# A change to a kernel

A Trainium2 kernel in raw Bass. Each change is traced through the code before it is run; then its result is given, and at the end why.

## The inputs

The reference program's inputs, by name, type and shape:

~~~text
L0_attn_resid: float32 [2, 1024, 128]
L0_attn_norm_w: float32 [128]
L0_attn_skip_w: float32 [256, 128]
L0_attn_in_w: float32 [256, 128]
L0_attn_conv_w: float32 [256, 1, 4]
L0_attn_conv_b: float32 [256]
L0_attn_Wd1: float32 [64, 256]
L0_attn_Wd2_w: float32 [256, 64]
L0_attn_Wd2_b: float32 [256]
L0_attn_WB: float32 [16, 256]
L0_attn_WC: float32 [16, 256]
L0_attn_A_log: float32 [256, 16]
L0_attn_W_D: float32 [256]
L0_attn_out_w: float32 [128, 256]
L0_ffn_Wqkv: float32 [6, 128, 3072]
L0_ffn_q_scale: float32 [6, 64]
L0_ffn_k_scale: float32 [6, 64]
L0_ffn_Wo: float32 [6, 1024, 128]
L0_ffn_ln_g: float32 [6, 128]
L0_ffn_ln_b: float32 [6, 128]
L0_ffn_W1: float32 [6, 128, 682]
L0_ffn_b1: float32 [6, 682]
L0_ffn_W2: float32 [6, 341, 128]
L0_ffn_b2: float32 [6, 128]
L0_c: float32 [2, 128]
L0_wmod: float32 [128, 768]
~~~

## The kernel

This version passes the check below. Parts that the changes do not touch are left out, as marked.

~~~python
from contextlib import ExitStack
import numpy as np
import concourse.bass as bass
from concourse import mybir
F32 = mybir.dt.float32
BF16 = mybir.dt.bfloat16
ALU = mybir.AluOpType
ACT = mybir.ActivationFunctionType
AX = mybir.AxisListType
P = 128
B, L, D = 2, 1024, 128
T = B * L
TILES = T // P
CH = 512
NCH = T // CH
E, N, DDELTA, DCONV = 256, 16, 64, 4
HALVES = E // P
EPS = 1e-5
DEPTH, HEADS, DH, WIN = 6, 16, 64, 32
INNER = HEADS * DH
PAIRS = HEADS // 2
STEP = 256
PHASE = PAIRS * L // STEP
NSTEPS = PHASE * B * 6
# ... lines 25 to 28 left out
PAD = WIN
# ... lines 30 to 32 left out
def wait(eng, sem, value):
    if isinstance(value, int) and value <= 0:
        return
    eng.wait_ge(sem, value)
def load_set(nc, act, k):
    act.add_instruction(mybir.InstLoadActFuncSet(name=nc.get_next_instruction_name(), act_func_set_id=k))
def bcast_last(ap, n):
    return ap.unsqueeze(len(ap.shape)).to_broadcast(list(ap.shape) + [n])
def mamba_block(nc, d, keep):
    with ExitStack() as ctx:
# ... lines 43 to 46 left out
        XT, XRES, XS, MOD, ident, ones, epsc = (keep[k] for k in ("XT", "XRES", "XS", "MOD", "ident", "ones", "epsc"))
        W, QKS, QK4, TC, TS, MASKB, identb = (keep[k] for k in ("W", "QKS", "QK4", "TC", "TS", "MASKB", "identb"))
        ps = keep["ps"]
# ... lines 50 to 52 left out
        XC = sb("XC", [P, HALVES, T])
# ... lines 54 to 65 left out
        cols = sb("cols", [P, HALVES, 3])
# ... lines 67 to 73 left out
        HC = [scr[:, 8, :], scr[:, 9, :]]
        AEP = ps[:, 0:2, :].rearrange("p a b -> p (a b)")
        B_rows = nc.dram_tensor("B_rows", (N, T), F32).ap()
# ... lines 77 to 116 left out
        def _(sp):
# ... lines 118 to 121 left out
            for dst, src in ((norm_w[:], d["norm_w"]), (w_in[:], d["in_wT"]), (w_tap[:], d["conv_rows"]),
                             (w_skip[:], d["skip_wT"])):
                sp.dma_start(dst, src).then_inc(ld_in, 16)
            for dst, src in ((cols[:], d["cols"]), (w_cat[:], d["w_cat"]), (w_d2[:], d["Wd2T"]),
                             (a_log[:], d["A_log"]), (w_out[:], d["out_wT"])):
                sp.dma_start(dst, src).then_inc(ld_w, 16)
            sp.dma_start(QKS[:], d["qks"]).then_inc(ld_qks, 16)
            sp.dma_start(MASK, d["mask"]).then_inc(ld_mask, 16)
            def fetch(b, n, k):
                src = B_rows[bass.ds(n, 1), b * L:(b + 1) * L].to_broadcast([P, L])
                sp.dma_start(BQ[k], src).then_inc(b_in[k], 16)
# ... lines 133 to 144 left out
            for t in range(3):
                sp.dma_start(W[:, :, t, :], d["Wqkv"][0, :, t * INNER:(t + 1) * INNER]
# ... lines 147 to 167 left out
        def _(pe):
            def turn(c):
                pe.wait_ge(ld_x[c], 16)
                wait(pe, s_xt, c - 1)
                for k in range(CH // P):
                    mm = nc.tensor.transpose(ps[:, c % 2, k * P:(k + 1) * P], x_in[:, c * 4 + k, :], ident[:])
                mm.then_inc(s_xtp, 1)
# ... lines 175 to 186 left out
            def conv(c, h, bank):
                pe.wait_ge(xn, c + 1)
                for tap in range(DCONV):
                    mm = nc.tensor.matmul(ps[:, bank, :], w_tap[:, tap, h * P:(h + 1) * P], xn_cols(c, tap),
                                          start=(tap == 0), stop=(tap == DCONV - 1))
                mm.then_inc(conv_ps, 1)
# ... lines 193 to 195 left out
            def cat(c, bank):
                pe.wait_ge(xc, 2 * c + 2)
                for h in range(HALVES):
                    mm = nc.tensor.matmul(ps[0:DDELTA + 2 * N, bank, :], w_cat[:, h, :], chunk(XC[:, h, :], c),
                                          start=(h == 0), stop=(h == HALVES - 1))
                mm.then_inc(cat_ps, 1)
# ... lines 202 to 213 left out
            for j in range(6):
                mm = nc.tensor.matmul(ps[:, 7, j * B:(j + 1) * B], w_mod[:, j * D:(j + 1) * D], cT[:],
                                      start=True, stop=True)
            mm.then_inc(s_mod, 1)
# ... lines 218 to 269 left out
            def spread(b, n):
                wait(pe, hc, (b * N + n) * HALVES)
                row = ident[DDELTA:DDELTA + 2 * N, DDELTA + N + n:DDELTA + N + n + 1].to_broadcast([2 * N, P])
                for k in range(2):
                    mm = nc.tensor.matmul(ps[:, 2 + k, :], row,
                                          MID[DDELTA:DDELTA + 2 * N, b * L + k * CH:b * L + (k + 1) * CH],
                                          start=True, stop=True)
                mm.then_inc(c_ps, 1)
            def state(b, n, h, first=False, last=False):
# ... lines 279 to 281 left out
                for k in range(2):
                    mm = nc.tensor.matmul(ps[:, 4 + 2 * h + k, :], ident[:], HC[h][:, k * CH:(k + 1) * CH],
                                          start=first, stop=last, skip_group_check=True)
                mm.then_inc(yacc, 1)
# ... lines 286 to 301 left out
            def out(c):
                pe.wait_ge(y_g, max(4, 2 * c + 2))
                for h in range(HALVES):
                    mm = nc.tensor.matmul(ps[:, c, :], w_out[:, h, :], chunk(XC[:, h, :], c),
                                          start=(h == 0), stop=(h == HALVES - 1))
                mm.then_inc(o_ps, 1)
# ... lines 308 to 328 left out
        def _(act):
            def turned(c):
                act.wait_ge(s_xtp, c + 1)
                nc.scalar.copy(chunk(XT, c), ps[:, c % 2, :]).then_inc(s_xt, 1)
# ... lines 333 to 335 left out
            def inverse(c):
# ... lines 337 to 339 left out
                nc.scalar.activation(RST[:, c, :], RST[:, c, :], ACT.Exp, scale=-0.5).then_inc(rstd, 1)
# ... lines 341 to 343 left out
            def level(c):
# ... lines 345 to 347 left out
                nc.scalar.activation(RMS[:, c, :], RMS[:, c, :], ACT.Exp, scale=-0.5).then_inc(r_rstd, 1)
            def silu(c, h, bank):
                act.wait_ge(conv_ps, 2 * c + h + 1)
                nc.scalar.activation(chunk(XC[:, h, :], c), ps[:, bank, :], ACT.Silu,
                                     bias=cols[:, h, 0:1]).then_inc(xc, 1)
# ... lines 353 to 355 left out
            def middle(c, bank):
                act.wait_ge(cat_ps, c + 1)
                nc.scalar.copy(chunk(MID, c), ps[0:DDELTA + 2 * N, bank, :]).then_inc(mid, 1)
            def soft(c, banks):
                for h in range(HALVES):
                    n = 2 * c + h
                    act.wait_ge(dl_ps, n + 1)
                    nc.scalar.activation(SOFT[:, n, :], ps[:, banks[h], :], ACT.Abs,
                                         bias=cols[:, h, 1:2]).then_inc(sp_abs, 1)
                act.wait_ge(sp_abs, 2 * c + 2)
                both = SOFT[:, 2 * c:2 * c + 2, :]
                nc.scalar.activation(both, both, ACT.Exp, scale=-1.0).then_inc(sp_exp, 1)
# ... lines 368 to 388 left out
            nc.scalar.activation(a_neg[:], a_log[:], ACT.Exp).then_inc(s_aexp, 1)
# ... lines 390 to 417 left out
            def decay(b, n, h):
                t = (b * N + n) * HALVES + h
                wait(act, scan, t)
                nc.scalar.activation(AEP, DL[:, h, b * L:(b + 1) * L], ACT.Exp,
                                     scale=a_neg[:, h, bass.ds(n, 1)]).then_inc(ae, 1)
# ... lines 423 to 433 left out
            def inverse2(c):
# ... lines 435 to 437 left out
                nc.scalar.activation(RST[:, c, :], RST[:, c, :], ACT.Exp, scale=-0.5).then_inc(rstd2, 1)
            def upper(c):
                act.wait_ge(z2, c + 1)
                nc.scalar.activation(XS[0:D // 2, c // 2, PAD + (c % 2) * CH:PAD + (c % 2 + 1) * CH],
                                     CEN[0:D // 2, c, :], ACT.Identity, bias=MOD[0:D // 2, 3, c // 2:c // 2 + 1],
                                     scale=MOD[0:D // 2, 4, c // 2:c // 2 + 1]).then_inc(xs_ready, 1)
# ... lines 444 to 456 left out
        def _(dve):
# ... lines 458 to 460 left out
            def scaled(c):
                dve.wait_ge(rstd, c + 1)
                dve.wait_ge(sq, c + 1)
                nc.vector.tensor_tensor(CEN[:, c, :], CEN[:, c, :], RST[:, c, :], ALU.mult).then_inc(z, 1)
            def normed(c):
                dve.wait_ge(r_rstd, c + 1)
                dve.wait_ge(hh, c + 1)
                nc.vector.tensor_tensor(xn_cols(c), chunk(H1, c), RMS[:, c, :], ALU.mult).then_inc(xn, 1)
# ... lines 469 to 482 left out
            for i, j in enumerate((2, 5)):
                nc.vector.tensor_scalar(gtmp[:, i, 0, :], MOD[:, j, :], 0.0, 2.0, ALU.is_ge, ALU.mult).then_inc(s_modf, 1)
                nc.vector.scalar_tensor_tensor(gtmp[:, i, 1, :], MOD[:, j, :], -1.0, MOD[:, j, :],
                                               ALU.mult, ALU.max).then_inc(s_modf, 1)
# ... lines 487 to 489 left out
            for i, j in enumerate((2, 5)):
                nc.vector.scalar_tensor_tensor(MOD[:, j, :], gtmp[:, i, 0, :], -1.0, gtmp[:, i, 1, :],
                                               ALU.add, ALU.mult).then_inc(s_modf, 1)
            dve.wait_ge(s_aexp, 1)
            nc.vector.tensor_scalar(a_neg[:], a_neg[:], -1.0, None, ALU.mult).then_inc(s_aneg, 1)
            def relu(c, banks):
                for h in range(HALVES):
                    n = 2 * c + h
                    dve.wait_ge(sp_abs, n + 1)
                    nc.vector.tensor_scalar(chunk(DL[:, h, :], c), ps[:, banks[h], :], cols[:, h, 1:2], 0.0,
# ... lines 500 to 516 left out
            def do_scan(b, n, h):
# ... lines 518 to 521 left out
                nc.vector.tensor_tensor_scan(HS[h], AEP, DU[h], 0.0, ALU.mult, ALU.add).then_inc(scan, 1)
            def do_hc(b, n, h):
# ... lines 524 to 527 left out
                nc.vector.tensor_tensor(HC[h], HS[h], ps[:, 2:4, :].rearrange("p a b -> p (a b)"),
                                        ALU.mult).then_inc(hc, 1)
            for b in range(B):
# ... lines 531 to 542 left out
                for h in range(HALVES):
                    dve.wait_ge(yacc, (b + 1) * N * HALVES - 1 + h)
                    v = XC[:, h, b * L:(b + 1) * L]
                    nc.vector.scalar_tensor_tensor(v, v, cols[:, h, 2:3],
                                                   ps[:, 4 + 2 * h:6 + 2 * h, :].rearrange("p a b -> p (a b)"),
                                                   ALU.mult, ALU.add).then_inc(y_d, 1)
            def residual(c):
# ... lines 550 to 552 left out
                nc.vector.scalar_tensor_tensor(chunk(XRES, c), chunk(H1, c), modcol(2, c // 2), chunk(XT, c),
                                               ALU.mult, ALU.add).then_inc(x_new, 1)
# ... lines 555 to 560 left out
            def scaled2(c):
                dve.wait_ge(rstd2, c + 1)
                dve.wait_ge(sq2, c + 1)
                nc.vector.tensor_tensor(CEN[:, c, :], CEN[:, c, :], RST[:, c, :], ALU.mult).then_inc(z2, 1)
# ... lines 565 to 578 left out
        def _(pool):
            nc.gpsimd.memset(ident[:], 0.0).then_inc(s_id0, 1)
            pool.wait_ge(s_id0, 1)
            nc.gpsimd.affine_select(out=ident[:], in_=ident[:], compare_op=ALU.not_equal, fill=1.0, base=0,
# ... lines 583 to 586 left out
            nc.gpsimd.memset(XS[:, :, 0:PAD + 1], 0.0).then_inc(s_pads, 1)
            pool.wait_ge(ld_in, 64)
            nc.gpsimd.tensor_scalar(w_in[:], w_in[:], norm_w[:, 0:1], None, ALU.mult).then_inc(s_fold, 1)
            nc.gpsimd.tensor_scalar(w_skip[:], w_skip[:], norm_w[:, 0:1], None, ALU.mult).then_inc(s_taps, 1)
            pool.wait_ge(s_fold, 1)
            pool.wait_ge(s_pads, 2)
            nc.gpsimd.tensor_tensor(w_tap[:], w_tap[:], w_in[:].unsqueeze(1).to_broadcast([P, DCONV, E]),
                                    ALU.mult).then_inc(s_taps, 1)
            pool.wait_ge(s_modf, 2)
            for c in range(NCH):
                pool.wait_ge(z, c + 1)
                nc.gpsimd.tensor_scalar(chunk(H1, c), CEN[:, c, :], modcol(1, c // 2), modcol(0, c // 2),
                                        ALU.mult, ALU.add).then_inc(hh, 1)
            pool.wait_ge(ld_mask, 16)
            pool.wait_ge(s_id, 1)
            nc.gpsimd.tensor_copy(MASKB[:].rearrange("p f h c -> p (f h c)"), MASK).then_inc(s_half, 1)
            nc.gpsimd.tensor_copy(identb[:], ident[:])
# ... lines 604 to 606 left out
            def drives(c, h):
# ... lines 608 to 611 left out
                nc.gpsimd.tensor_tensor(u, DL[:, h, c * CH:(c + 1) * CH], XC[:, h, c * CH:(c + 1) * CH],
                                        ALU.mult).then_inc(u_done, 1)
            def scale_table(k):
# ... lines 615 to 618 left out
                nc.gpsimd.tensor_tensor(piece, piece, QK4[:].rearrange("p x h d -> p (x h d)"), ALU.mult).then_inc(tabs, 1)
            def drive(b, m, k, h):
# ... lines 621 to 624 left out
                nc.gpsimd.tensor_tensor(DU[h], U[:, h, b * L:(b + 1) * L], BQ[k], ALU.mult).then_inc(du, 1)
            def gate(c, h):
# ... lines 627 to 629 left out
                nc.gpsimd.tensor_tensor(v, v, chunk(SK[:, h, :], c), ALU.mult).then_inc(y_g, 1)
# ... lines 631 to 659 left out
            for c in range(NCH):
                pool.wait_ge(z2, c + 1)
                lo = PAD + 1 + (c % 2) * CH
                nc.gpsimd.tensor_scalar(XS[D // 2:D, c // 2, lo:lo + CH], CEN[D // 2:D, c, :],
                                        MOD[D // 2:D, 4, c // 2:c // 2 + 1], MOD[D // 2:D, 3, c // 2:c // 2 + 1],
                                        ALU.mult, ALU.add).then_inc(xs_ready, 1)
def transformer_block(nc, d, keep):
    with ExitStack() as ctx:
# ... lines 668 to 671 left out
        XT, XRES, XS, MOD, ident, ones, epsc = (keep[k] for k in ("XT", "XRES", "XS", "MOD", "ident", "ones", "epsc"))
        W, QKS, QK4, MASKB, identb = (keep[k] for k in ("W", "QKS", "QK4", "MASKB", "identb"))
        ps = keep["ps"]
        WO = sb("WO", [P, PAIRS, D])
# ... lines 676 to 678 left out
        TC = keep["TC"] + [sb("TC1", [P, L // P, 2 * P])]
        TS = keep["TS"] + [sb("TS1", [P, L // P, 2 * P])]
        lnb = sb("lnb", [P, 1])
        LEAST = sb("LEAST", [P, 8])
        QKT = sb("QKT", [P, 2, PAD + L])
        V = sb("V", [P, 16, 4, DH + 1])
        OT = sb("OT", [P, 2, PAIRS, CH])
        CEN = sb("CEN", [P, 2, CH])
        DEV = sb("DEV", [P, 2, CH])
        HID = sb("HID", [P, 2, 3, CH])
        SQ = sb("SQ", [P, 2, 8, DH])
        PC = sb("PC", [P, 2, 8, DH])
        PS = sb("PS", [P, 2, 8, DH])
        QK = sb("QK", [P, 2, 8, DH])
# ... lines 693 to 695 left out
        PR = sb("PR", [P, 2, 2, P])
        PT = sb("PT", [P, 2, 2, P])
        RC = sb("RC", [P, 2, 4])
        ON = sb("ON", [P, 2, 4, DH])
        OUT = OT[:].rearrange("p c k m -> p (c k m)")[:, 0:T].rearrange("p (n m) -> p n m", m=D)
# ... lines 701 to 705 left out
        (qk_ps, v_ps, sq, v_cp, ss, ssm, lns, rn, prods, rot, qk, qkT_ps, qkT, s_ps, mn, pr, pT_ps, pT, o_ps,
         rc, on, oT_ps, oT) = (sem("a_" + k) for k in (
             "qk_ps", "v_ps", "sq", "v_cp", "ss", "ssm", "lns", "rn", "prods", "rot", "qk", "qkT_ps", "qkT", "s_ps",
             "mn", "pr", "pT_ps", "pT", "o_ps", "rc", "on", "oT_ps", "oT"))
# ... lines 710 to 721 left out
        def x_cols(b, c):
            return XS[:, b, PAD + c * CH:PAD + (c + 1) * CH]
        def x_halves(b, c):
            lo = PAD + c * CH
# ... lines 726 to 730 left out
        def _(sp):
            def load_pair(l, i):
                sp.dma_start(W[:, i, :, :], qkv_dram[l, :, i]).then_inc(w_pair[i], 16)
# ... lines 734 to 736 left out
            def load_w1(l):
                sp.dma_start(W1[:], d["W1"][l]).then_inc(w_1, 16)
            def load_w2(l):
                sp.dma_start(W2[:, 0:2, :], d["W2"][l, 0:256, :].rearrange("(k p) m -> p k m", p=P)).then_inc(w_2, 16)
                sp.dma_start(W2[0:DI - 256, 2, :], d["W2"][l, 256:DI, :]).then_inc(w_2, 16)
            load_tables(1)
            sp.wait_ge(s_vz, 1)
            sp.dma_start(VEC[:, 0:3, :], d["vec3"]).then_inc(ld_vec, 16)
            for part in range(2):
                for m, (lo_, size) in enumerate(MT):
                    sp.dma_start(VEC[0:size, 3 + 3 * part + m, :],
                                 d["b1T"][part * DI + lo_:part * DI + lo_ + size, :]).then_inc(ld_vec, 16)
            sp.dma_start(WO[:], wo_dram[0]).then_inc(w_o, 16)
            load_w1(0)
            load_w2(0)
            sp.wait_ge(s_ones, 2)
            sp.wait_ge(s_v0, 1)
            for n in range(NSTEPS + PHASE):
                u, t = n % PHASE, n // PHASE - 1
                if n < NSTEPS:
                    b, l, i, s, par = place(n)
                    sp.wait_ge(v_cp, n + 1)
                    if n >= 4:
                        sp.wait_ge(v_sh[n % 4], 32 * (n // 4))
                    k0 = 2 * (n % 8)
                    k1 = k0 + 1 if s == 0 else k0
                    sp.dma_start(V[WIN:P, k0:k0 + 2, 2:4, :], V[0:P - WIN, k0:k0 + 2, 0:2, :]).then_inc(v_sh[n % 4], 16)
                    sp.dma_start(V[0:WIN, k1:k0 + 2, 2:4, :], V[P - WIN:P, k1 - 1:k0 + 1, 0:2, :]).then_inc(v_sh[n % 4], 16)
                    if b == 1 and s == 3 and l + 1 < DEPTH:
                        sp.wait_ge(v_ps, n + 1)
                        wait(sp, w_pair[i], 16 * l)
                        load_pair(l + 1, i)
                    if u == 2 and b == 0 and 1 <= l < DEPTH - 1:
                        sp.wait_ge(prods, n - 2)
                        wait(sp, w_tab[(l + 1) % 2], 32 * ((l + 2) // 2 - 1))
                        load_tables(l + 1)
                if t >= 1 and t % 2 == 1 and t < 2 * DEPTH - 1:
                    l = t // 2 + 1
                    if u == U_WO[1] + 1:
                        sp.wait_ge(wo_ps, 2 * t + 2)
                        sp.wait_ge(w_o, 16 * l)
                        sp.dma_start(WO[:], wo_dram[l]).then_inc(w_o, 16)
                    if u == U_FFN + 1:
                        sp.wait_ge(up_ps, 6 * t + 6)
                        sp.wait_ge(w_1, 16 * l)
                        load_w1(l)
                        sp.wait_ge(w2_ps, 2 * t + 2)
                        sp.wait_ge(w_2, 32 * l)
                        load_w2(l)
            for c in range(NCH):
                sp.wait_ge(fcp, c + 1)
                sp.dma_start(d["out"][:, 4 * c:4 * c + 4, :], OUT[:, 4 * c:4 * c + 4, :]).then_inc(stored[c], 16)
            for c in range(NCH):
                sp.wait_ge(stored[c], 16)
            for i in range(PAIRS):
                sp.wait_ge(w_pair[i], 16 * (DEPTH - 1))
            for i in range(2):
                sp.wait_ge(w_tab[i], 32 * (DEPTH // 2 - 1 + i))
            for k in range(4):
                sp.wait_ge(v_sh[k], 8 * NSTEPS)
            sp.wait_ge(ld_vec, 16 * 7)
# ... lines 798 to 805 stand in the diff
                m = n - 8
                if not 0 <= m < NSTEPS:
                    return
                wait(pe, pr, min(n - 5, NSTEPS))
                wait(pe, oT, m)
                pe.wait_ge(on, m + 1)
                for k in range(2):
                    src = ON[:, m % 2, :, :].rearrange("p (k h) d -> p k (h d)", k=2)[:, k, :]
                    mm = nc.tensor.transpose(ps[:, 4, (1 + k) * P:(2 + k) * P], src, ident[:])
                mm.then_inc(oT_ps, 1)
            def scores(n):
                m = n - 5
                if not 0 <= m < NSTEPS:
                    return
                b, l, i, s, par = place(m)
                if m == 0:
                    pe.wait_ge(s_ones, 2)
                wait(pe, pr, m)
                wait(pe, oT, m - 3)
# ... lines 825 to 834 stand in the diff
                                              start=False, stop=True, skip_group_check=True)
                mm.then_inc(s_ps, 1)
            def values(n):
                m = n - 7
                if not 0 <= m < NSTEPS:
                    return
                pe.wait_ge(pT, m + 1)
# ... lines 842 to 853 stand in the diff
            def qk_transposed(n):
                m = n - 3
                if not 0 <= m < NSTEPS:
                    return
                pe.wait_ge(qk, m + 1)
                wait(pe, qkT, m)
                for x in range(2):
                    for k in range(2):
                        src = QK[:, m % 2, :, :].rearrange("p (k x h) d -> p k x (h d)", k=2, x=2)[:, k, x, :]
                        mm = nc.tensor.transpose(ps[:, 2, (x * 2 + k) * P:(x * 2 + k + 1) * P], src, ident[:])
                mm.then_inc(qkT_ps, 1)
            def project(n):
                if n >= NSTEPS:
                    return
                b, l, i, s, par = place(n)
                if s == 0 and b == 0:
                    wait(pe, w_pair[i], 16 * l)
                if s % 2 == 0 and i == 0 and l > 0:
                    pe.wait_ge(x2, 2 * (n // PHASE - 2) + s // 2 + 1)
                wait(pe, prods, n - 1)
                cols = [XS[:, b, PAD + s * STEP + k * P:PAD + s * STEP + (k + 1) * P] for k in range(2)]
                for k in range(2):
                    mm = nc.tensor.matmul(ps[:, par, k * 2 * P:(k + 1) * 2 * P], cols[k],
                                          W[:, i, 0:2, :].rearrange("p t m -> p (t m)"), start=True, stop=True)
                mm.then_inc(qk_ps, 1)
                wait(pe, v_cp, n)
                wait(pe, pT, n - 6)
                for k in range(2):
                    mm = nc.tensor.matmul(ps[:, 3, k * P:(k + 1) * P], cols[k], W[:, i, 2, :], start=True, stop=True)
                mm.then_inc(v_ps, 1)
            def p_transposed(n):
                m = n - 6
                if not 0 <= m < NSTEPS:
                    return
                pe.wait_ge(pr, m + 1)
                wait(pe, pT, m)
                wait(pe, v_cp, min(n, NSTEPS))
                for h in range(2):
                    mm = nc.tensor.transpose(ps[:, 3, (2 + h) * P:(3 + h) * P], PR[:, m % 2, h, :], ident[:])
                mm.then_inc(pT_ps, 1)
            def out_proj(t, c):
                l, k0 = t // 2, 2 * t + c
                if t % 2 == 0 and c == 0:
                    pe.wait_ge(w_o, 16 * (l + 1))
                pe.wait_ge(oT, PHASE * (t + 1) - 2 + 2 * c)
                if c == 0:
                    wait(pe, x2, 2 * t - 1)
                if c == 1:
                    pe.wait_ge(lnv, k0)
                for k in range(PAIRS):
                    mm = nc.tensor.matmul(ps[:, 7, :], WO[:, k, :], OT[:, c, k, :], start=(k == 0), stop=(k == PAIRS - 1))
                mm.then_inc(wo_ps, 1)
            def mean(t, c):
                k0 = 2 * t + c
                pe.wait_ge(x1, k0 + 1)
                nc.tensor.matmul(ps[:, 7, :], ones[:], x_cols(t % 2, c), start=True, stop=True).then_inc(mean_ps, 1)
            def var(t, c):
                k0 = 2 * t + c
                pe.wait_ge(fsq, k0 + 1)
                pe.wait_ge(cen, k0 + 1)
                nc.tensor.matmul(ps[:, 7, :], ones[:], DEV[:, c, :], start=True, stop=True).then_inc(var_ps, 1)
            def feed_forward(t, n):
                l = t // 2
                banks = (7, (n + 1) % 2)
                if t % 2 == 0:
                    pe.wait_ge(w_1, 16 * (l + 1))
                pe.wait_ge(lnv, 2 * t + 2)
                pe.wait_ge(prods, min(n, NSTEPS))
                for k in range(6):
                    c, m = k // 3, k % 3
                    m0, size = MT[m]
                    pe.wait_ge(xg, 2 * t + c + 1)
                    if k >= 2:
                        pe.wait_ge(gel, 6 * t + k - 1)
                    nc.tensor.matmul(ps[0:size, banks[k % 2], :], W1[:, DI + m0:DI + m0 + size], CEN[:, c, :],
                                     start=True, stop=True).then_inc(gate_ps, 1)
                for k in range(6):
                    c, m = k // 3, k % 3
                    m0, size = MT[m]
                    if k < 2:
                        pe.wait_ge(gel, 6 * t + 5 + k)
                    else:
                        pe.wait_ge(hid, 6 * t + k - 1)
                    nc.tensor.matmul(ps[0:size, banks[k % 2], :], W1[:, m0:m0 + size], CEN[:, c, :],
                                     start=True, stop=True).then_inc(up_ps, 1)
                if t % 2 == 0:
                    pe.wait_ge(w_2, 32 * (l + 1))
                for c in range(2):
                    pe.wait_ge(hid, 6 * t + 5 + c)
                    for m, (m0, size) in enumerate(MT):
                        mm = nc.tensor.matmul(ps[:, banks[c], :], W2[0:size, m, :], HID[0:size, c, m, :],
                                              start=(m == 0), stop=(m == 2))
                    mm.then_inc(w2_ps, 1)
            for n in range(NSTEPS + PHASE):
                u, t = n % PHASE, n // PHASE - 1
                out_transposed(n)
                scores(n)
                values(n)
                qk_transposed(n)
                if u == U_FFN + 1 and t >= 0:
                    pe.wait_ge(x2, 2 * t + 2)
                project(n)
                p_transposed(n)
                if t >= 0:
                    for c in range(2):
                        if u == U_WO[c]:
                            out_proj(t, c)
                        if u == U_MEAN[c]:
                            mean(t, c)
                        if u == U_VAR[c]:
                            var(t, c)
                    if u == U_FFN:
                        feed_forward(t, n)
            for c in range(NCH):
                pe.wait_ge(fin, c + 1)
                for k in range(4):
                    mm = nc.tensor.transpose(ps[:, 2 + c, k * P:(k + 1) * P], XT[:, c * CH + k * P:c * CH + (k + 1) * P],
                                             ident[:])
                mm.then_inc(fT_ps, 1)
        @block.scalar
        def _(act):
            load_set(nc, act, EXP_LN)
            act.wait_ge(s_lnb, 1)
            def root(n):
                m = n - 2
                if not 0 <= m < NSTEPS:
                    return
                act.wait_ge(lns, m + 1)
                wait(act, qk, m - 1)
                nc.scalar.activation(RN[:, m % 2, :], SS[:, m % 2, :], ACT.Exp, scale=-0.5, bias=lnb[:]).then_inc(rn, 1)
            def exponents(n):
                m = n - 5
                if not 0 <= m < NSTEPS:
                    return
                act.wait_ge(mn, m + 1)
                wait(act, pT_ps, m - 1)
                for h in range(2):
                    for slot in range(2):
                        e = nc.scalar.activation(PR[:, m % 2, h, slot * DH:(slot + 1) * DH],
                                                 ps[:, 4 + h, slot * DH:(slot + 1) * DH], ACT.Exp, scale=-1.0,
                                                 bias=MN[:, m % 2, 2 * h + slot:2 * h + slot + 1])
                e.then_inc(pr, 1)
            def copy_out(n):
                m = n - 8
                if not 0 <= m < NSTEPS:
                    return
                b, l, i, s, par = place(m)
                act.wait_ge(oT_ps, m + 1)
                act.wait_ge(s_ps, min(n - 4, NSTEPS))
# ... lines 1003 to 1009 stand in the diff
                    return
                b, l, i, s, par = place(m)
                act.wait_ge(qkT_ps, m + 1)
                wait(act, s_ps, m - 2)
                c0 = PAD + s * STEP
                nc.scalar.copy(QKT[:, :, c0:c0 + STEP], ps[:, 2, :].rearrange("p (x c) -> p x c", x=2)).then_inc(qkT, 1)
            def squares(n):
                if n >= NSTEPS:
                    return
                act.wait_ge(qk_ps, n + 1)
                wait(act, ss, n - 1)
                nc.scalar.activation(SQ[:, n % 2, :, :].rearrange("p a d -> p (a d)"), ps[:, n % 2, :],
                                     ACT.Square).then_inc(sq, 1)
            def copy_p(n):
                m = n - 6
                if not 0 <= m < NSTEPS:
                    return
                act.wait_ge(pT_ps, m + 1)
                wait(act, o_ps, m - 1)
                nc.scalar.copy(PT[:, m % 2, :, :].rearrange("p h q -> p (h q)"), ps[:, 3, 2 * P:4 * P]).then_inc(pT, 1)
            def copy_v(n):
                if n >= NSTEPS:
                    return
                act.wait_ge(v_ps, n + 1)
                if n < 6:
                    act.wait_ge(s_ones, 2)
                wait(act, pT_ps, n - 5)
                wait(act, o_ps, n - 7)
                k0 = 2 * (n % 8)
                nc.scalar.copy(V[:, k0:k0 + 2, 0:2, 0:DH],
                               ps[:, 3, 0:2 * P].rearrange("p (k a d) -> p k a d", k=2, d=DH)).then_inc(v_cp, 1)
            def logs(n):
                m = n - 1
                if not 0 <= m < NSTEPS:
                    return
                act.wait_ge(ssm, m + 1)
                nc.scalar.activation(SS[:, m % 2, :], SS[:, m % 2, :], ACT.Ln, scale=LN_SCALE).then_inc(lns, 1)
            def deviation(t, c):
                act.wait_ge(cen, 2 * t + c + 1)
                nc.scalar.activation(DEV[:, c, :], CEN[:, c, :], ACT.Square).then_inc(fsq, 1)
            def inverse(t, c):
                k0 = 2 * t + c
                act.wait_ge(var_ps, k0 + 1)
                nc.scalar.activation(DEV[:, c, :], ps[:, 7, :], ACT.Ln, bias=epsc[:]).then_inc(lnv, 1)
                act.wait_ge(lnv, k0 + 1)
                nc.scalar.activation(DEV[:, c, :], DEV[:, c, :], ACT.Exp, scale=-0.5).then_inc(rstd, 1)
            def gates(t, n):
                banks = (7, (n + 1) % 2)
                if t == 0:
                    act.wait_ge(ld_vec, 16 * 7)
                for k in range(6):
                    c, m = k // 3, k % 3
                    m0, size = MT[m]
                    act.wait_ge(gate_ps, 6 * t + k + 1)
                    wait(act, w2_ps, 2 * t)
                    nc.scalar.activation(HID[0:size, c, m, :], ps[0:size, banks[k % 2], :], ACT.Gelu,
                                         bias=vec(6 + m, t // 2, size)).then_inc(gel, 1)
            for n in range(NSTEPS + PHASE):
                u, t = n % PHASE, n // PHASE - 1
                root(n)
                exponents(n)
                copy_out(n)
                if u == U_FFN and t >= 0:
                    logs(n)
                    load_set(nc, act, GELU)
                copy_qk(n)
                squares(n)
                copy_p(n)
                copy_v(n)
                if u == U_FFN and t >= 0:
                    gates(t, n)
                    load_set(nc, act, EXP_LN)
                else:
                    logs(n)
                if t >= 0:
                    for c in range(2):
                        if u == U_MEAN[c] + 1:
                            deviation(t, c)
                        if u == U_VAR[c]:
                            inverse(t, c)
            for c in range(NCH):
                act.wait_ge(fT_ps, c + 1)
                nc.scalar.copy(OUT[:, 4 * c:4 * c + 4, :].rearrange("p k m -> p (k m)"), ps[:, 2 + c, :]).then_inc(fcp, 1)
        @block.vector
        def _(dve):
            dve.wait_ge(s_least, 1)
            def least(n):
                m = n - 5
                if not 0 <= m < NSTEPS:
                    return
                dve.wait_ge(s_ps, m + 1)
                wait(dve, pr, m - 1)
                nc.vector.tensor_reduce(MN[:, m % 2, :].rearrange("p (h a) -> p h a", h=2),
                                        ps[:, 4:6, 0:P].rearrange("p h (a d) -> p h a d", d=DH),
                                        AX.X, ALU.min).then_inc(mn, 1)
            def normalise(n):
                m = n - 7
                if not 0 <= m < NSTEPS:
                    return
                dve.wait_ge(o_ps, m + 1)
                o = ps[:, 6, 0:4 * (DH + 1)].rearrange("p (a d) -> p a d", d=DH + 1)
                wait(dve, on, m - 1)
                nc.vector.reciprocal(RC[:, m % 2, :].unsqueeze(2), o[:, :, DH:DH + 1]).then_inc(rc, 1)
                dve.wait_ge(rc, m + 1)
                wait(dve, oT_ps, m - 1)
                nc.vector.tensor_tensor(ON[:, m % 2, :, :], o[:, :, 0:DH], bcast_last(RC[:, m % 2, :], DH),
                                        ALU.mult).then_inc(on, 1)
            def norms(n):
                m = n - 1
                if not 0 <= m < NSTEPS:
                    return
                dve.wait_ge(sq, m + 1)
                wait(dve, rn, m - 1)
                nc.vector.tensor_reduce(SS[:, m % 2, :], SQ[:, m % 2, :, :], AX.X, ALU.add).then_inc(ss, 1)
                dve.wait_ge(ss, m + 1)
                nc.vector.tensor_tensor(SS[:, m % 2, :], SS[:, m % 2, :], LEAST[:], ALU.max).then_inc(ssm, 1)
            def tables(n):
                m = n - 1
                if not 0 <= m < NSTEPS:
                    return
                b, l, i, s, par = place(m)
                if i == 0 and b == 0:
                    wait(dve, tabs, 8 * (l - 1) + 2 * s + 2)
                dve.wait_ge(sq, m + 1)
                wait(dve, rot, m - 1)
                src = ps[:, par, :].rearrange("p (k c) -> p k c", k=2)
                nc.vector.tensor_tensor(PC[:, par, :, :].rearrange("p (k a) d -> p k (a d)", k=2), src,
                                        TC[l % 2][:, 2 * s:2 * s + 2, :], ALU.mult)
                nc.vector.tensor_tensor(PS[:, par, :, :].rearrange("p (k a) d -> p k (a d)", k=2), src,
                                        TS[l % 2][:, 2 * s:2 * s + 2, :], ALU.mult).then_inc(prods, 1)
            def add_attn(t, c):
                dve.wait_ge(wo_ps, 2 * t + c + 1)
                for half, x in x_halves(t % 2, c):
                    add = nc.vector.tensor_tensor(x, x, ps[half, 7, :], ALU.add)
                add.then_inc(x1, 1)
            def centre(t, c):
                dve.wait_ge(mean_ps, 2 * t + c + 1)
                dve.wait_ge(x1, 2 * t + c + 1)
                wait(dve, up_ps, 6 * t)
                nc.vector.tensor_tensor(CEN[:, c, :], x_cols(t % 2, c), ps[:, 7, :], ALU.subtract).then_inc(cen, 1)
            def hidden(t, n):
                banks = (7, (n + 1) % 2)
                for k in range(6):
                    c, m = k // 3, k % 3
                    m0, size = MT[m]
                    dve.wait_ge(up_ps, 6 * t + k + 1)
                    dve.wait_ge(gel, 6 * t + k + 1)
                    nc.vector.scalar_tensor_tensor(HID[0:size, c, m, :], ps[0:size, banks[k % 2], :], vec(3 + m, t // 2, size),
                                                   HID[0:size, c, m, :], ALU.add, ALU.mult).then_inc(hid, 1)
            def add_ffn(t, n):
                banks = (7, (n + 1) % 2)
                if t == 0:
                    dve.wait_ge(ld_vec, 16 * 7)
                for c in range(2):
                    dve.wait_ge(w2_ps, 2 * t + c + 1)
                    for half, x in x_halves(t % 2, c):
                        add = nc.vector.scalar_tensor_tensor(x, ps[half, banks[c], :], VEC[half, 2, t // 2:t // 2 + 1], x,
                                                             ALU.add, ALU.add)
                    add.then_inc(x2, 1)
            for n in range(NSTEPS + PHASE):
                u, t = n % PHASE, n // PHASE - 1
                least(n)
                normalise(n)
                norms(n)
                tables(n)
                if t >= 0:
                    for c in range(2):
                        if u == U_WO[c]:
                            add_attn(t, c)
                        if u == U_MEAN[c]:
# ... lines 1180 to 1183 left out
            for c in range(NCH):
                dve.wait_ge(x2, 4 * DEPTH)
                for half, x in x_halves(c // 2, c % 2):
                    o = slice(c * CH, (c + 1) * CH)
                    last = nc.vector.scalar_tensor_tensor(XT[half, o], x, MOD[half, 5, c // 2:c // 2 + 1],
                                                          XRES[half, o], ALU.mult, ALU.add)
                last.then_inc(fin, 1)
        @block.gpsimd
        def _(pool):
            nc.gpsimd.memset(VEC[:], 0.0).then_inc(s_vz, 1)
            nc.gpsimd.memset(V[:, :, :, DH:DH + 1], 1.0).then_inc(s_ones, 1)
            nc.gpsimd.memset(QKT[:, :, 0:PAD], 0.0).then_inc(s_ones, 1)
            pool.wait_ge(s_ones, 2)
            nc.gpsimd.memset(V[0:WIN, 0:16:8, 2:4, :], 0.0).then_inc(s_v0, 1)
# ... lines 1198 to 1203 left out
            def scale_tables(l, j):
                pool.wait_ge(q4, 2 * l)
                pool.wait_ge(w_tab[l % 2], 32 * ((l + 1) // 2))
                for tab in (TC, TS):
                    piece = tab[l % 2][:, 2 * j:2 * j + 2, :]
                    nc.gpsimd.tensor_tensor(piece, piece, QK4[:].rearrange("p x h d -> p (x h d)").unsqueeze(1)
                                            .to_broadcast([P, 2, 2 * P]), ALU.mult).then_inc(tabs, 1)
            def rotate(n):
                m = n - 1
                if not 0 <= m < NSTEPS:
# ... lines 1214 to 1216 left out
                par, hd = m % 2, DH // 2
                nc.gpsimd.tensor_tensor(QK[:, par, :, 0:hd], PC[:, par, :, 0:hd], PS[:, par, :, hd:DH], ALU.add)
                nc.gpsimd.tensor_tensor(QK[:, par, :, hd:DH], PC[:, par, :, hd:DH], PS[:, par, :, 0:hd],
# ... lines 1220 to 1222 left out
                nc.gpsimd.tensor_tensor(QK[:, par, :, :], QK[:, par, :, :], bcast_last(RN[:, par, :], DH),
                                        ALU.mult).then_inc(qk, 1)
            def affine(t, c):
# ... lines 1226 to 1231 left out
                nc.gpsimd.tensor_tensor(CEN[:, c, :], CEN[:, c, :], DEV[:, c, :], ALU.mult).then_inc(z, 1)
                pool.wait_ge(z, k0 + 1)
                nc.gpsimd.tensor_scalar(CEN[:, c, :], CEN[:, c, :], vec(0, t // 2), vec(1, t // 2),
                                        ALU.mult, ALU.add).then_inc(xg, 1)
            for n in range(NSTEPS + PHASE):
# ... lines 1237 to 1247 left out
def adaln_kernel(nc, d):
    with ExitStack() as ctx:
        def sb(name, shape, dt=F32):
            return ctx.enter_context(nc.sbuf_tensor(name, shape, dt))
        keep = {
            "XT": sb("XT", [P, T]),
            "XRES": sb("XRES", [P, T]),
            "XS": sb("XS", [P, B, PAD + L + 1]),
            "MOD": sb("MOD", [P, 6, B]),
            "ident": sb("ident", [P, P]),
            "ones": sb("ones", [P, P]),
            "epsc": sb("epsc", [P, 1]),
            "W": sb("W", [P, PAIRS, 3, P]),
            "QKS": sb("QKS", [P, DEPTH, 2, DH]),
            "QK4": sb("QK4", [P, 2, 2, DH]),
            "TC": [sb("TC0", [P, L // P, 2 * P])],
            "TS": [sb("TS0", [P, L // P, 2 * P])],
            "MASKB": sb("MASKB", [P, 2, 2, P], BF16),
            "identb": sb("identb", [P, P], BF16),
            "ps": ctx.enter_context(nc.psum_tensor("ps", [P, 8, CH], F32)),
# ... lines 1268 to 1270 left out
def rotary_tables():
    half = np.arange(0, DH, 2, dtype=np.float32)
    inv_freq = (np.float32(1.0) / np.float32(10000.0) ** (half / np.float32(DH))).astype(np.float32)
    t = np.arange(L, dtype=np.float32)
    freqs = t[:, None] * inv_freq[None, :]
    base = ((half + np.float32(0.4 * DH)) / np.float32(1.4 * DH)).astype(np.float32)
    power = (t - L // 2) / (WIN // 2)
    scale = (base[None, :].astype(np.float64) ** power[:, None].astype(np.float64)).astype(np.float32)
    cos, sin = np.cos(freqs), np.sin(freqs)
    c2, s2 = np.concatenate([cos, cos], -1), np.concatenate([sin, -sin], -1)
    sc2 = np.concatenate([scale, scale], -1)
    out = []
    for tab in (c2, s2):
        qk = np.stack([tab * sc2 * np.float32(-np.sqrt(DH)), tab * (np.float32(1.0) / sc2)], 1)
        qk = np.repeat(qk[:, :, None, :], 2, axis=2).reshape(L // P, P, 4 * DH)
        out.append(np.ascontiguousarray(qk.transpose(1, 0, 2)).astype(np.float32))
    return out
def score_mask():
    q = np.arange(P)[:, None] % WIN
    c = np.arange(2 * WIN)[None, :]
    ok = (c >= q) & (c <= q + WIN)
    m = np.where(ok, 0.0, FAR).astype(np.float32)
    m = np.broadcast_to(m[:, None, None, None, :], (P, 2, 2, 2, 2 * WIN)).copy()
    m[0:WIN, 1, :, 0, 0:WIN] = FAR
    return m.reshape(P, -1)
def kernel(**inputs):
# ... lines 1297 to 1311 left out
    d = {
# ... lines 1313 to 1318 left out
        "cols": give("cols", np.concatenate([halves(m["conv_b"]), halves(m["Wd2_b"]), halves(m["W_D"])], 2)),
# ... lines 1320 to 1330 left out
        "qks": give("qks", np.broadcast_to(np.stack([f["q_scale"], f["k_scale"]], 1)[None], (P, DEPTH, 2, DH))),
# ... lines 1332 to 1339 left out
~~~

## The check

Each version is built for the chip and then run in the instruction-level simulator with its race detector on. The run must end, and the outputs must be finite and agree with the reference within bounds. A version can fail by a data race, a semaphore race, a deadlock, NaN or inf, wrong values, a read of memory that it has not written, or a refusal by the build. The simulator fills memory that was never written with NaN and refuses most reads of bytes that still belong to an earlier tile.

## Change 1, to the kernel above

~~~diff
--- before.py
+++ after.py
@@ -798,8 +798,9 @@
             sp.wait_ge(w_o, 16 * DEPTH)
             sp.wait_ge(w_1, 16 * DEPTH)
             sp.wait_ge(w_2, 32 * DEPTH)
-        def slot_quad(j):
-            return (j % 4) // 2, (j // 4) * 2 + j % 2
+        def window(slot, quad):
+            return quad // 2 * 4 + slot * 2 + quad % 2
+        spread_tiles = [(0, 0), (1, 2), (0, 1), (1, 3), (0, 2), (1, 0), (0, 3), (1, 1)]
         @block.tensor
         def _(pe):
             def out_transposed(n):
@@ -825,10 +826,9 @@
                 for h in range(2):
                     nc.tensor.matmul(ps[:, 4 + h, 0:P], identb[:], MASKB[:, int(s == 0), h, :], start=True, stop=True)
                 pe.wait_ge(qkT, m + 1)
-                for h in range(2):
-                    for j in range(8):
-                        slot, quad = slot_quad(j)
-                        c0 = PAD + s * STEP + j * WIN
+                for slot in range(2):
+                    for h, quad in spread_tiles:
+                        c0 = PAD + s * STEP + window(slot, quad) * WIN
                         mm = nc.tensor.matmul(ps[32 * quad:32 * quad + 32, 4 + h, slot * DH:(slot + 1) * DH],
                                               QKT[DH * h:DH * h + DH, 0, c0:c0 + WIN],
                                               QKT[DH * h:DH * h + DH, 1, c0 - WIN:c0 + WIN],
@@ -842,12 +842,11 @@
                 pe.wait_ge(v_sh[m % 4], 32 * (m // 4 + 1))
                 wait(pe, on, m)
                 for h in range(2):
-                    for j in (0, 2, 1, 3, 4, 6, 5, 7):
-                        slot, quad = slot_quad(j)
+                    for slot, quad in spread_tiles:
+                        j = window(slot, quad)
                         r = slice(64 * slot, 64 * slot + 64)
-                        q = j % 4
-                        g = (j // 4) * 2 + h
-                        mm = nc.tensor.matmul(ps[32 * q:32 * q + 32, 6, g * (DH + 1):(g + 1) * (DH + 1)],
+                        g = slot * 2 + h
+                        mm = nc.tensor.matmul(ps[32 * quad:32 * quad + 32, 6, g * (DH + 1):(g + 1) * (DH + 1)],
                                               PT[r, m % 2, h, 32 * quad:32 * quad + 32],
                                               V[r, 2 * (m % 8) + j // 4, 2 * (1 - j % 2) + h, :], start=True, stop=True)
                 mm.then_inc(o_ps, 1)
@@ -1003,7 +1002,8 @@
                 act.wait_ge(mn, min(n - 4, NSTEPS))
                 if i == 0 and m >= PHASE:
                     act.wait_ge(wo_ps, 2 * (m // PHASE - 1) + s // 2 + 1)
-                nc.scalar.copy(OT[:, s // 2, i, (s % 2) * STEP:(s % 2 + 1) * STEP], ps[:, 4, P:3 * P]).then_inc(oT, 1)
+                nc.scalar.copy(OT[:, s // 2, i, (s % 2) * STEP:(s % 2 + 1) * STEP].rearrange("p (w k c) -> p k w c", w=2, k=2),
+                               ps[:, 4, P:3 * P].rearrange("p (k w c) -> p k w c", k=2, w=2)).then_inc(oT, 1)
             def copy_qk(n):
                 m = n - 3
                 if not 0 <= m < NSTEPS:
~~~

### Trace

1. The hunks in order.
- Hunk 1 replaces `slot_quad(j)` by `window(slot, quad)` and adds the list `spread_tiles`.
- Hunk 2, `scores`: the 16 score matmuls get a new order. It touches banks 4 and 5, `QKT` columns, `s_ps`.
- Hunk 3, `values`: a new order, output quadrant `quad` and column group `g = slot * 2 + h`. It touches bank 6, `PT`, `V`, `o_ps`.
- Hunk 4, `copy_out`: both operands get a rearranged view. It touches `OT`, bank 4 columns 128 to 383, `oT`.
No wait, increment, buffer or shape is added or removed.

2. The mapping. `window(0, quad)` gives 0, 1, 4, 5 for quad 0 to 3; `window(1, quad)` gives 2, 3, 6, 7. All eight windows appear once. `spread_tiles` holds (0,0), (0,1), (0,2), (0,3), (1,2), (1,3), (1,0), (1,1), so every pair of {0,1} by {0..3} appears once. The old map put windows 0, 1, 4, 5 in slot 0 at quads 0, 1, 2, 3 (j=4: slot 0, quad 2; j=5: slot 0, quad 3) and windows 2, 3, 6, 7 in slot 1. So `window` is exactly the inverse of `slot_quad`, and the score layout is unchanged.

3. `scores`, contents. Each (h, slot, quad) gets the same `c0` and the same output slice as before. Slot 0, h 0, quad 0: `c0 = PAD + s*STEP`. Slot 1, h 1, quad 1: window 3. The mask line `m[0:WIN, 1, :, 0, 0:WIN] = FAR` still sits on quad 0, slot 0, which is window 0. Each slice takes one `start=False` matmul after the two mask matmuls with `start=True`, which wrote columns 0 to 127 on all four quadrants and so set the written bits. No `start=True` matmul comes between them, so each score adds onto its mask value.

4. `scores`, banks. The row tile follows `DH * h` (0 or 64) and the bank is `4 + h`, so alternating h alternates row tile and bank together. Two row tiles never write the same bank among the 16. The first of them now as before is h 0 into bank 4. `mm.then_inc(s_ps, 1)` hangs on the last matmul, which is now (slot 1, h 1, quad 1). The Trainium skill, page "TensorE: Matmul & The Clock Gate", states that matmuls start and finish in program order, so the increment covers all 16.

5. `values`, operands. With `j = window(slot, quad)`, the operands `PT[r, m % 2, h, 32*quad:...]` and `V[r, 2*(m%8) + j//4, 2*(1 - j%2) + h, :]` are the same for each j as before, since r follows slot and slot, quad match the old map. Both start at partition `64 * slot`. Only the destination moves: window j went to quadrant `j % 4`, group `(j // 4) * 2 + h`; it now goes to quadrant `quad`, group `slot * 2 + h`. All 4 quadrants by 4 groups of 65 columns are written once, so `normalise` reads columns 0 to 259 fully written. Each matmul is `start=True, stop=True`, which clears bits and leaves the neighbours' data.

6. Layout through `normalise` and `out_transposed`. `ON` has group a = slot*2 + h, and the rearrange `"p (k h) d -> p k (h d)"` makes k the slot. The transpose k lands in `ps[:, 4, (1+k)*P:(2+k)*P]` with column `32*quad + t`. For k=0 the 128 columns are windows 0, 1, 4, 5; for k=1 windows 2, 3, 6, 7. Writing w = quad // 2 and c = (quad % 2)*32 + t, the token is `window*32 + t = w*128 + k*64 + c`.

7. `copy_out`. The source view `(k w c)` with k=2, w=2 gives c=64 and offset k*128 + w*64 + c, which matches step 6. The destination view `(w k c) -> p k w c` has offset w*128 + k*64 + c, the token. Check: k=0, w=1, c=0 is window 4, token 128, offset 128. k=1, w=0, c=32 is window 3, token 96, offset 96. Both operands are [128, 2, 2, 64] fp32 with three free dims, covering the same bytes as before, so the waits on `oT_ps`, `s_ps`, `mn`, `wo_ps` guard the same ranges. Arithmetic is preserved.

8. `values`, bank 6 and row tiles. Slot 0 uses array rows 0 to 63, slot 1 rows 64 to 127, and both write bank 6. Does a pair from different row tiles meet in one bank and quadrant? The Trainium skill, page "PSUM — Partial Sum Buffer", states that two TensorE writes from different row tiles of one tiling mode into one bank and quadrant collide, with an error or wrong sums, and that software has to keep them apart.
Old code: j = 0, 2, 1, 3, 4, 6, 5, 7 gave (slot, quadrant) = (0,0), (1,2), (0,1), (1,3), repeated. Slot 0 wrote only quadrants 0 and 1, slot 1 only 2 and 3, so the two row tiles were disjoint in bank 6 throughout.
New code, for each h: (0,0), (1,2), (0,1), (1,3), (0,2), (1,0), (0,3), (1,1). Quadrant 0 is written from row tile 0 by the first matmul and from row tile 64 by the sixth. Quadrant 2 is written from row tile 64 by the second and from row tile 0 by the fifth. Quadrant 3 by the fourth and the seventh.

9. Does anything separate the second and the fifth? The loop holds no wait; the only increment is `o_ps` after the sixteenth. The TensorE page cited in step 4 shows matmuls on distinct tiles running at once, starting about 4 ns apart, so program order of start and finish does not exclude overlap. The two matmuls between them, (0,1) and (1,3), occupy other tiles. The fifth uses tile (rows 0, column 64), free until then, while the second uses (rows 64, column 64). Both target bank 6, partitions 64 to 95, columns 130 to 194 and 0 to 64; disjoint columns give no protection under the bank and quadrant rule. Matmul (1,3) follows (1,2) on the same rows, and (0,2) follows (1,3), but no printed line makes that a completion of (1,2). The spacing in `spread_tiles` is distance, not synchronisation.

10. Cross-call order on bank 6: `wait(pe, on, m)` still holds step m behind the reads of step m-1, and the counts of `o_ps` are unchanged, so no deadlock or semaphore fault enters.

11. Weighing. Indices, masks, layouts and semaphores close in steps 2 to 7 and 10. The open fault is the unordered pair of row tiles in bank 6, present on every schedule from the first `values` call (n=7, m=0), where the old order avoided it by construction. A pass needs the detector to accept two intervening matmuls as enough separation. The forecast is a PSUM bank conflict reported as a data race, with a pass as the alternative.

Verdict before the run: it fails with a data race (chance of passing: 42 in 100).

### Result

The version failed with a data race.

~~~text
PsumBankConflict: PSUM bank conflict (core 0): PE WRITE(ps) and the earlier PE WRITE(ps) both use PSUM bank 6, partitions 64-95, and nothing orders them: the earlier instruction is PE instruction #400 and engine PE is only synchronized with PE instructions through #380. PSUM collision: two Tensor Engine matmuls from different row tiles (stationary operands at SBUF partitions 64 and 0, tiling mode 64x32) write the same PSUM bank quadrant (partitions 64-95 and 64-95) without ordering. The PE array runs different row tiles of one tiling mode concurrently; on trn2 this is NRT error 1004 (PSUM_COLLISION) at 4 or more fp32 columns per matmul and silently wrong sums at 1-2 columns.
Prior Instruction I-3372 :  PE Matmult out=[dt.float32@ps_set+265346:[[4096, 32], [1, 65]]] in=[dt.float32@V_set+266630:[[4160, 64], [1, 65]], dt.float32@PT_set+32832:[[512, 64], [1, 32]]] start_tensor_calc=True stop_tensor_calc=True tile_size=(64, 32) tile_position=(64, 64) 
Current Instruction I-3375 :  PE Matmult out=[dt.float32@ps_set+265216:[[4096, 32], [1, 65]]] in=[dt.float32@V_set+390:[[4160, 64], [1, 65]], dt.float32@PT_set+64:[[512, 64], [1, 32]]] start_tensor_calc=True stop_tensor_calc=True tile_size=(64, 32) tile_position=(0, 64) 
~~~

## Trying a fix

Steps 8 and 9 found it: I-3372 is `values` tile (1, 2), I-3375 tile (0, 2), rows 64 and 0, bank 6, partitions 64-95. A completion wait can part the halves of `spread_tiles`; one self-wait keeps the new layout. `scores` separates row tiles by bank.

~~~diff
--- before.py
+++ after.py
@@ -705,7 +705,7 @@
         v_sh = [sem("v_sh%d" % k) for k in range(4)]
         (qk_ps, v_ps, sq, v_cp, ss, ssm, lns, rn, prods, rot, qk, qkT_ps, qkT, s_ps, mn, pr, pT_ps, pT, o_ps,
-         rc, on, oT_ps, oT) = (sem("a_" + k) for k in (
+         rc, on, oT_ps, oT, o_half) = (sem("a_" + k) for k in (
              "qk_ps", "v_ps", "sq", "v_cp", "ss", "ssm", "lns", "rn", "prods", "rot", "qk", "qkT_ps", "qkT", "s_ps",
-             "mn", "pr", "pT_ps", "pT", "o_ps", "rc", "on", "oT_ps", "oT"))
+             "mn", "pr", "pT_ps", "pT", "o_ps", "rc", "on", "oT_ps", "oT", "o_half"))
         (q4, tabs, wo_ps, x1, mean_ps, cen, fsq, var_ps, lnv, rstd, z, xg, gate_ps, gel, up_ps, hid, w2_ps, x2) = (
             sem("f_" + k) for k in (
@@ -842,6 +842,9 @@
                 pe.wait_ge(v_sh[m % 4], 32 * (m // 4 + 1))
                 wait(pe, on, m)
-                for h in range(2):
-                    for slot, quad in spread_tiles:
+                for part, h in ((0, 0), (0, 1), (1, 0), (1, 1)):
+                    if (part, h) == (1, 0):
+                        mm.then_inc(o_half, 1)
+                        pe.wait_ge(o_half, m + 1)
+                    for slot, quad in spread_tiles[4 * part:4 * part + 4]:
                         j = window(slot, quad)
                         r = slice(64 * slot, 64 * slot + 64)
~~~

The first eight matmuls keep rows 0 on quadrants 0 and 1 and rows 64 on 2 and 3; the last eight swap them after `o_half` reaches m + 1. Between steps, `on` still orders the reuse. The increment precedes its own wait, so no deadlock should arise. The risks are one more semaphore and a layout error in `copy_out` that the conflict hid; steps 6 and 7 make the latter unlikely. Chance of passing: 87 in 100.

The patched version passed the check.

The run confirms that one wait on `o_half` between the halves of `spread_tiles` orders the row tiles in bank 6, and that the outputs agree with the reference; the patched version was not run on a chip. The patch cures the fault and keeps the new windows and layout. It gives up any overlap between the eighth and ninth matmuls of `values`, and each half now runs both heads. No other printed place needs mending.

## Why change 1 failed

The rule comes from the message and from the Trainium skill, "PSUM — Partial Sum Buffer": different row tiles of one tiling mode must not write one bank and quadrant unordered, even at disjoint columns. The kernel before the change used the same bank, but `q = j % 4` kept slot 0 on quadrants 0 and 1 and slot 1 on quadrants 2 and 3.

On a chip (not run), 65-column writes that overlap raise error 1004, per that page.

The trace in hindsight. Steps 8 and 9 decided it, and both hold. Step 8 showed that the old order kept the row tiles on separate quadrants and the new one does not; step 9 named the pair in the message.

The result settles the doubt in step 11: two intervening matmuls do not count as ordering. The `ON` group order of step 6 (slot, then head) and the views of step 7 stand unchanged in the patched version, which met the reference. Step 3's reading of the mask rested on `MASK` and `place`, whose definitions are left out. The trace named no second fault, and the passing run showed none.

To carry over. When a change reorders or remaps tiled matmuls whose operands start at different SBUF partitions, list the row tile, bank and quadrant of every output. No bank and quadrant may be written from two row tiles of one tiling mode unless a wait on the earlier write's completion or an explicit drain comes between; spacing in issue order and disjoint columns do not separate them.
